# A change to a kernel

A Trainium2 kernel in raw Bass. Each change is traced through the code before it is run; then its result is given, and at the end why.

## The kernel

This version passes the check below. Parts that the changes do not touch are left out, as marked.

~~~python
import concourse.bass as bass
from concourse import mybir
from concourse.alu_op_type import AluOpType as ALU
from contextlib import ExitStack
def bass_preln_gnn(
    nc: bass.Bass,
    x: bass.AP,
    src: bass.AP,
    dst: bass.AP,
    edge_attr: bass.AP,
    msg_w1: bass.AP,
    msg_b1: bass.AP,
# ... lines 13 to 19 left out
):
    f32 = mybir.dt.float32
    bf16 = mybir.dt.bfloat16
    i32 = mybir.dt.int32
    ACT = mybir.ActivationFunctionType
    AX = mybir.AxisListType
    NODES, D = x.shape
    EDGES, DE = edge_attr.shape
    EPS = 1e-5
    P = 128
    T = 16
    GN = P * T
    C = 4
    GE = P * C
# ... lines 34 to 40 stand in the diff
    FAR = 1 << 20
    SQD = float(D) ** 0.5
    NT = T + 2 * C
    LN = 12
    SB = 10
    SW = EDGES // SB
    FLAT = 4 * SW + (4 + SB) * GE + 2
    assert SW * SB == EDGES
    ctx = ExitStack()
    with ctx:
        def sb(name, shape, dt=f32):
            return ctx.enter_context(nc.sbuf_tensor(name, shape, dt))
        def ps(name):
            return ctx.enter_context(nc.psum_tensor(name, [P, 512], f32))
        def sem(name):
            return ctx.enter_context(nc.semaphore(name))
        mask_dram = nc.dram_tensor("mask_dram", [G, GE], bf16, kind="Internal").ap()
        src_sorted = nc.dram_tensor("src_sorted", [EDGES, 1], i32, kind="Internal").ap()
        dst_sorted = nc.dram_tensor("dst_sorted", [EDGES, 1], i32, kind="Internal").ap()
        erow_dram = nc.dram_tensor("erow_dram", [G * GE, D], f32, kind="Internal").ap()
        attr_sorted = nc.dram_tensor("attr_sorted", [EDGES, DE], f32, kind="Internal").ap()
        W1a, W1b = sb("W1a", [D, D]), sb("W1b", [DE, D])
# ... lines 63 to 79 stand in the diff
        mask = [sb(f"mask{s}", [P, GE], bf16) for s in range(2)]
# ... lines 81 to 87 stand in the diff
        st_q, st_dd, st_v = sb("st_q", [P, NT]), sb("st_dd", [P, NT]), sb("st_v", [P, NT])
        st_root, st_r = sb("st_root", [P, NT]), sb("st_r", [P, NT])
        mean = [sb(f"mean{s}", [P, NT]) for s in range(2)]
        rstd = [sb(f"rstd{s}", [P, NT]) for s in range(2)]
        shift = [sb(f"shift{s}", [P, NT]) for s in range(2)]
        DEXT = FLAT - GE - 2
        dext = flat[0:G, DEXT:DEXT + GE + 2].bitcast(i32)
        d_prev, d_cur, d_next = dext[:, 0:GE], dext[:, 1:GE + 1], dext[:, 2:GE + 2]
        srow = ueT[0:G, :, :].rearrange("g c p -> g (c p)").bitcast(i32)
        gidx = sb("gidx", [G, 1], i32)
        bound = sb("bound", [G, 1])
        lastg = sb("lastg", [G, 1])
        far_flag = sb("far_flag", [G, 1])
        sf, df, wf = hsT[0:G, :], hdT[0:G, :], zT[0:G, :]
        same_next, bad = mT[0:G, :], preT[0:G, :]
# ... lines 103 to 110 stand in the diff
        bP = [ps("bP0"), ps("bP1")]
# ... lines 112 to 122 stand in the diff
        s_idc, s_bad = sem("s_idc"), sem("s_bad")
        s_sorted_keys = sem("s_sorted_keys")
        s_flag_ps, s_flag = sem("s_flag_ps"), sem("s_flag")
        s_mrow, s_idf, s_idx_ps, s_idx = sem("s_mrow"), sem("s_idf"), sem("s_idx_ps"), sem("s_idx")
        s_w2t_ps, s_w2t, s_v_ps, s_v = sem("s_w2t_ps"), sem("s_w2t"), sem("s_v_ps"), sem("s_v")
        s_ln = sem("s_ln")
        s_root = sem("s_root")
# ... lines 130 to 136 stand in the diff
        v_run, v_pree, v_out, v_oute = sem("v_run"), sem("v_pree"), sem("v_out"), sem("v_oute")
        v_init = sem("v_init")
        r_blk, r_step, r_rank, r_row, r_scat, r_dma = (sem(n) for n in ("r_blk", "r_step", "r_rank", "r_row", "r_scat", "r_dma"))
        r_iota, r_col = sem("r_iota"), sem("r_col")
        s_gi, s_oi = sem("s_gi"), sem("s_oi")
        dst_blk = flat[0:G, 0:SW].bitcast(i32)
        pos_blk = flat[0:G, SW:2 * SW]
        cmp_a, cmp_b = flat[0:G, 2 * SW:3 * SW], flat[0:G, 3 * SW:4 * SW]
        base_f = 4 * SW
        own = flat[0:G, base_f:base_f + GE]
        own_b = flat[0:G, base_f + GE:base_f + 2 * GE]
        part = flat[0:G, base_f + 2 * GE:base_f + 2 * GE + SB * GE].rearrange("p (b c) -> p b c", b=SB)
        rank = flat[0:G, base_f + (2 + SB) * GE:base_f + (3 + SB) * GE].bitcast(i32)
        attr_row = cmp_a[:, 0:DE]
# ... lines 151 to 156 stand in the diff
            return t[bass.ds(base, GE), :].rearrange("(p c) d -> p c d", c=C)
        def col(v):
            return v.rearrange("(n a) -> n a", a=1)
        block = ctx.enter_context(nc.Block())
        @block.sync
        def _(sp):
            def load_x(base, s):
                sp.dma_start(xin[s][:, :, :], node_rows(x, base)).then_inc(s_x[s], 16)
            def load_keys(d):
                mid = bass.AP(tensor=d.tensor, offset=d.offset + GE - 1, ap=[[GE, LAST - 1], [1, GE + 2]])
                sp.dma_start(dext[1:LAST, :], mid).then_inc(s_dext, 16)
                sp.dma_start(dext[0:1, 1:GE + 2], d[0:GE + 1].rearrange("(a n) -> a n", a=1)).then_inc(s_dext, 16)
                sp.dma_start(dext[LAST:G, 0:GE + 1], d[EDGE_LAST - 1:EDGES].rearrange("(a n) -> a n", a=1)).then_inc(s_dext, 16)
            def load_src(v):
                sp.dma_start(srow[0:LAST, :], v[0:LAST * GE].rearrange("(g n) -> g n", n=GE)).then_inc(s_srow, 16)
                sp.dma_start(srow[LAST:G, :], v[EDGE_LAST:EDGES].rearrange("(g n) -> g n", n=GE)).then_inc(s_srow, 16)
            sp.wait_ge(s_fill, 2)
            load_keys(dst)
            load_x(0, 0)
# ... lines 176 to 184 stand in the diff
                for b in range(SB):
                    if b:
                        sp.wait_ge(r_step, 4 * GE * b)
                    sp.dma_start(dst_blk, dst[b * SW:(b + 1) * SW].partition_broadcast(G)).then_inc(r_blk, 16)
                sp.wait_ge(r_rank, 1)
                def attr_column(c):
                    rest = edge_attr[0:LAST * GE, :].rearrange("(g n) d -> g n d", n=GE)[:, c, :]
                    sp.dma_start(attr_row[0:LAST, :], rest).then_inc(r_row, 16)
                    sp.dma_start(attr_row[LAST:G, :], edge_attr[bass.ds(c + EDGE_LAST, 1), :]).then_inc(r_row, 16)
# ... lines 194 to 197 left out
                sp.wait_ge(r_scat, GE * 48)
# ... lines 199 to 208 left out
            def load_edges(g, base, s):
                m = mask_dram[bass.ds(g, 1), :].rearrange("a n -> (a n)")
                sp.dma_start(mask[s][:, :], m.partition_broadcast(P)).then_inc(s_ea[s], 16)
                with sp.If(unsorted != 0):
                    sp.dma_start(ea[s][:, :, :], attr_rows(attr_sorted, base)).then_inc(s_ea[s], 16)
                with sp.If(unsorted == 0):
# ... lines 215 to 247 stand in the diff
            pool.memset(ident[:, :], 0.0).then_inc(s_ident, 1)
            pool.memset(ones[:, :], 1.0).then_inc(s_ident, 1)
            pool.wait_ge(s_ident, 2)
            pool.affine_select(out=ident[:, :], in_=ident[:, :], compare_op=ALU.not_equal, fill=1.0,
                               base=0, pattern=[[-1, P]], channel_multiplier=1).then_inc(s_ident, 1)
            pool.wait_ge(s_ident, 3)
            pool.wait_ge(s_flag, 1)
            unsorted = pool.value_load(flags[0:1, 0:1])
# ... lines 256 to 262 stand in the diff
                with pool.Fori(0, GE) as c:
                    pool.wait_ge(r_row, (c + 1) * 32)
                    pool.tensor_copy(rank_col, rank[:, bass.ds(c, 1)]).then_inc(r_col, 1)
                    pool.tensor_copy(src_col, srow[:, bass.ds(c, 1)]).then_inc(r_col, 1)
                    pool.tensor_copy(dst_col, dext[:, bass.ds(c + 1, 1)]).then_inc(r_col, 1)
                    pool.wait_ge(r_col, 3 * (c + 1))
                    carry_wait()
                    off = bass.IndirectOffsetOnAxis(rank_col, 0)
                    pool.indirect_dma_start(attr_sorted, off, attr_row, None).then_inc(r_scat, 16)
# ... lines 272 to 289 stand in the diff
                carry_wait()
# ... lines 291 to 372 stand in the diff
            act.wait_ge(s_w2t_ps, 1)
            nc.scalar.activation(W2T[:, :], bM[:, 0:D], ACT.Copy).then_inc(s_w2t, 1)
            act.wait_ge(s_v_ps, 1)
            nc.scalar.activation(V[:, :], bE[:, 0:D], ACT.Copy).then_inc(s_v, 1)
            nc.scalar.activation(vb[:, :], bE[:, D:D + 1], ACT.Copy).then_inc(s_v, 1)
            act.wait_ge(s_v, 2)
            act.wait_ge(s_w, 160)
# ... lines 380 to 385 left out
            act.wait_ge(s_ln, LN)
            norm_edges(0, 0, range(2 * C))
            def evac_u(g, k):
# ... lines 389 to 395 stand in the diff
                nc.scalar.activation(eaT[:, :], bM[0:DE, :], ACT.Copy).then_inc(a_ea, 1)
                act.wait_ge(p_hs, g + 1)
                relu_scaled(hsT[:, :], bT[0][:, :]).then_inc(a_hs, 1)
                evac_u(g, 0)
                act.wait_ge(p_hT, Q * g + 3)
                relu_scaled(hT[0][:, :], bT[1][:, :]).then_inc(a_hT, 1)
                act.wait_ge(p_z, g + 1)
                nc.scalar.activation(zT[:, :], bP[1][:, :], ACT.Relu, bias=b1[:, 0:1]).then_inc(a_z, 1)
                evac_u(g, 1)
                act.wait_ge(p_hd, g + 1)
                relu_scaled(hdT[:, :], bT[0][:, :]).then_inc(a_hd, 1)
                act.wait_ge(p_m, g + 1)
                wait(act, v_run, g)
                nc.scalar.activation(mT[:, :].rearrange("d (p c) -> d c p", c=C),
                                     bM[:, :].rearrange("d (c p) -> d c p", c=C), ACT.Identity,
                                     bias=vb[:, 0:1]).then_inc(a_m, 1)
                if more:
                    root(g + 1)
                act.wait_ge(p_hT, Q * g + 4)
                relu_scaled(hT[1][:, :], bT[1][:, :]).then_inc(a_hT, 1)
                evac_u(g, 2)
                act.wait_ge(v_pree, g + 1)
                nc.scalar.activation(ueT[:, :, :].rearrange("d c p -> d (c p)"), preT[:, :], ACT.Relu,
# ... lines 419 to 443 stand in the diff
            nc.vector.tensor_tensor(out=bad[:, :], in0=d_cur, in1=d_next, op=ALU.is_gt).then_inc(s_idc, 1)
            dve.wait_ge(s_idc, 1)
            nc.vector.reduce_sum(bad_sum[:, 0:1], bad[:, :], axis=AX.X).then_inc(s_bad, 1)
            dve.wait_ge(s_flag_ps, 1)
            nc.vector.tensor_copy(flags[0:1, 0:1], bE[0:1, 0:1]).then_inc(s_flag, 1)
            dve.wait_ge(s_flag, 1)
# ... lines 450 to 460 stand in the diff
                        nc.vector.tensor_scalar(cmp_a, dst_blk, df[:, bass.ds(c, 1)], 32768.0, ALU.subtract, ALU.mult).then_inc(r_step, 1)
                        dve.wait_ge(r_step, n + 1)
                        nc.vector.scalar_tensor_tensor(out=cmp_b, in0=cmp_a, scalar=own_b[:, bass.ds(c, 1)], in1=pos_blk,
                                                       op0=ALU.subtract, op1=ALU.add).then_inc(r_step, 1)
# ... lines 465 to 467 left out
                        nc.vector.reduce_sum(part[:, b, bass.ds(c, 1)], cmp_a, axis=AX.X).then_inc(r_step, 1)
                    count_column(0)
                    with dve.Fori(1, GE) as c:
# ... lines 471 to 477 stand in the diff
            V_ = nc.vector
            V_.tensor_tensor(out=mrow[:, :], in0=d_cur, in1=d_prev, op=ALU.is_equal).then_inc(s_mrow, 1)
            V_.tensor_tensor(out=same_next[:, :], in0=d_cur, in1=d_next, op=ALU.is_equal).then_inc(s_idc, 1)
            V_.tensor_copy(df[:, :], d_cur).then_inc(s_idf, 1)
            V_.tensor_copy(sf[:, :], srow[:, :]).then_inc(s_idf, 1)
            V_.tensor_scalar(bound[:, :], gidx[:, :], float(GN), float(GN), ALU.mult, ALU.add).then_inc(s_idc, 1)
            V_.tensor_scalar(lastg[:, :], gidx[:, :], float(LAST), float(FAR), ALU.is_equal, ALU.mult).then_inc(s_idc, 1)
            dve.wait_ge(s_idc, 4)
            V_.tensor_scalar(bound[:, :], bound[:, :], float(NODE_LAST), lastg[:, 0:1], ALU.min, ALU.add).then_inc(s_idc, 1)
            dve.wait_ge(s_idf, 2)
            V_.scalar_tensor_tensor(out=wf[:, :], in0=same_next[:, :], scalar=float(FAR), in1=df[:, :],
                                    op0=ALU.mult, op1=ALU.add).then_inc(s_idf, 1)
            dve.wait_ge(s_idc, 5)
            V_.tensor_scalar(bad[:, :], df[:, :], bound[:, 0:1], None, ALU.is_ge).then_inc(s_idc, 1)
            dve.wait_ge(s_idc, 6)
            V_.reduce_sum(bad_sum[:, 1:2], bad[:, :], axis=AX.X).then_inc(s_bad, 1)
            for n, (t, bank) in enumerate(((src_idx, bT[0]), (dst_idx, bT[1]), (out_idx, bP[0]))):
                dve.wait_ge(s_idx_ps, n + 1)
                V_.tensor_copy(t[:, :, :].rearrange("p g c -> p c g"),
                               bank[:, 0:C * G].rearrange("p (c g) -> p c g", c=C)).then_inc(s_idx, 1)
            dve.wait_ge(s_flag_ps, 2)
            V_.tensor_copy(flags[0:1, 1:2], bE[0:1, 256:257]).then_inc(s_flag, 1)
            def ln_variance(g, s):
# ... lines 501 to 506 left out
                V_.tensor_tensor(out=st_dd[:, :], in0=st_dif[:, :], in1=st_dif[:, :], op=ALU.mult).then_inc(s_ln, 1)
                dve.wait_ge(s_ln, n + 3)
                V_.tensor_scalar(mean[s][:, :], st_sum[:, :], 0.5, None, ALU.mult).then_inc(s_ln, 1)
                dve.wait_ge(s_ln, n + 4)
                V_.scalar_tensor_tensor(out=st_v[:, :], in0=st_dd[:, :], scalar=float(D) / 4, in1=st_q[:, :],
                                        op0=ALU.mult, op1=ALU.add).then_inc(s_ln, 1)
                dve.wait_ge(s_ln, n + 6)
                V_.tensor_scalar(st_v[:, :], st_v[:, :], float(D) * EPS, None, ALU.add).then_inc(s_ln, 1)
            def ln_rstd(g, s):
                n = LN * g + 7
                dve.wait_ge(s_root, g + 1)
                V_.reciprocal(st_r[:, :], st_root[:, :]).then_inc(s_ln, 1)
                dve.wait_ge(s_ln, n + 1)
                V_.scalar_tensor_tensor(out=st_dd[:, :], in0=st_r[:, :], scalar=-0.5, in1=st_r[:, :],
                                        op0=ALU.mult, op1=ALU.mult).then_inc(s_ln, 1)
                dve.wait_ge(s_ln, n + 2)
                V_.tensor_tensor(out=st_q[:, :], in0=st_dd[:, :], in1=st_v[:, :], op=ALU.mult).then_inc(s_ln, 1)
                dve.wait_ge(s_ln, n + 3)
                V_.scalar_tensor_tensor(out=rstd[s][:, :], in0=st_q[:, :], scalar=1.5, in1=st_r[:, :],
                                        op0=ALU.add, op1=ALU.mult).then_inc(s_ln, 1)
# ... lines 527 to 538 stand in the diff
            stats(0, range(T, NT)).then_inc(s_tiles_stats, 1)
            ln_variance(0, 0)
# ... lines 541 to 597 stand in the diff
            pe.wait_ge(s_ident, 3)
            pe.wait_ge(s_bad, 1)
            mm(bE[0:1, 0:1], bad_sum[:, 0:1], ones[0:G, 0:1], start=True, stop=True).then_inc(s_flag_ps, 1)
            pe.wait_ge(s_w, 160)
            nc.tensor.transpose(bM[:, 0:D], W2[:, :], ident[:, :]).then_inc(s_w2t_ps, 1)
            pe.wait_ge(s_w2t, 1)
            pe.wait_ge(s_flag, 1)
            mm(bE[:, 0:D], W2T[:, :], U1b[:, :], start=True, stop=True)
            mm(bE[:, D:D + 1], U1b[:, :], b2[:, 0:1], start=True, stop=True).then_inc(s_v_ps, 1)
            pe.wait_ge(s_idf, 3)
            for t, bank in ((sf, bT[0]), (df, bT[1]), (wf, bP[0])):
                for c in range(C):
                    last = nc.tensor.transpose(bank[:, c * G:(c + 1) * G],
                                               t[:, :].rearrange("g (p c) -> g c p", c=C)[:, c, :], ident[0:G, 0:G])
                last.then_inc(s_idx_ps, 1)
            pe.wait_ge(s_bad, 2)
            pe.wait_ge(s_v, 2)
            mm(bE[0:1, 256:257], bad_sum[:, 1:2], ones[0:G, 0:1], start=True, stop=True).then_inc(s_flag_ps, 1)
            def transpose4(bank, tiles, width=P):
                for k, t in enumerate(tiles):
                    last = nc.tensor.transpose(bank[0:width, k * P:(k + 1) * P], t, ident[:, :])
                return last
            def quarter(s, q):
                return [y[s][:, k, :] for k in range(4 * q, 4 * q + 4)]
# ... lines 622 to 638 stand in the diff
                pe.wait_ge(s_ye, 2 * g + 1)
                pe.wait_ge(a_hT, Q * g + 1)
                transpose4(bT[0], [ys[s][:, c, :] for c in range(C)]).then_inc(p_hs, 1)
                wait(pe, a_u, Q * g)
                update(g, 0, hT[0])
                pe.wait_ge(s_y, Q * g + 3)
                pe.wait_ge(a_hT, Q * g + 2)
                transpose4(bT[1], quarter(s, 2)).then_inc(p_hT, 1)
                pe.wait_ge(a_hs, g + 1)
                mm(bP[1][:, :], W1a[:, :], hsT[:, :], start=True, stop=False)
                pe.wait_ge(a_ea, g + 1)
                mm(bP[1][:, :], W1b[:, :], eaT[:, :], start=False, stop=True).then_inc(p_z, 1)
                pe.wait_ge(a_u, Q * g + 1)
                update(g, 1, hT[1])
                pe.wait_ge(s_ye, 2 * g + 2)
                transpose4(bT[0], [yd[s][:, c, :] for c in range(C)]).then_inc(p_hd, 1)
# ... lines 655 to 661 stand in the diff
                pe.wait_ge(s_y, Q * g + 4)
                pe.wait_ge(a_hT, Q * g + 3)
# ... lines 664 to 690 stand in the diff
    import numpy as _np
    import concourse.bacc as _bacc
# ... lines 693 to 705 left out
~~~

## The check

Each version is built for the chip and then run in the instruction-level simulator with its race detector on. The run must end, and the outputs must be finite and agree with the reference within bounds. A version can fail by a data race, a semaphore race, a deadlock, NaN or inf, wrong values, a read of memory that it has not written, or a refusal by the build. The simulator fills memory that was never written with NaN and refuses most reads of bytes that still belong to an earlier tile.

## Change 1, to the kernel above

~~~diff
--- before.py
+++ after.py
@@ -34,7 +34,8 @@
     Q = T // 4
     G = -(-NODES // GN)
     LAST = G - 1
-    assert G == -(-EDGES // GE)
+    R = 4
+    assert G == -(-EDGES // GE) and LAST % R == 0
     NODE_LAST = NODES - GN
     EDGE_LAST = EDGES - GE
     CARRY_LAST = EDGE_LAST - 1 - (LAST - 1) * GE
@@ -63,17 +64,20 @@
         W2, W2T, U1b, V = sb("W2", [D, D]), sb("W2T", [D, D]), sb("U1b", [D, D]), sb("V", [D, D])
         U1a, U2 = sb("U1a", [D, D]), sb("U2", [D, D])
         b1, b2, c1, vb = sb("b1", [D, 1]), sb("b2", [D, 1]), sb("c1", [D, 1]), sb("vb", [D, 1])
-        c2 = sb("c2", [P, D])
+        c2 = sb("c2", [3, D])
+        c2_hi, c2_mid, c2_lo = (sb(n, [3, D], bf16) for n in ("c2_hi", "c2_mid", "c2_lo"))
+        c2_rest, c2_rest2, c2_sum, c2_sum2 = (sb(n, [3, D]) for n in ("c2_rest", "c2_rest2", "c2_sum", "c2_sum2"))
+        c2_parts = sb("c2_parts", [3, 4, D], bf16)
+        ones3 = sb("ones3", [3, P], bf16)
         ident = sb("ident", [P, P])
         ones = sb("ones", [P, 1])
-        pad = sb("pad", [1, 1])
-        xin = [sb(f"xin{s}", [P, T, D]) for s in range(2)]
+        pad = sb("pad", [1, 2])
+        xin = [sb(f"xin{s}", [P, T, D]) for s in range(R)]
         y = [sb(f"y{s}", [P, T, D]) for s in range(2)]
-        xo = [sb(f"xo{s}", [P, T, D]) for s in range(2)]
         hT = [sb(f"hT{s}", [D, 512]) for s in range(2)]
         uT = [sb(f"uT{q}", [D, 4, P]) for q in range(Q)]
         xs = [sb(f"xs{s}", [P, C, D]) for s in range(2)]
-        xd = [sb(f"xd{s}", [P, C, D]) for s in range(2)]
+        xd = [sb(f"xd{s}", [P, C, D]) for s in range(R)]
         ys = [sb(f"ys{s}", [P, C, D]) for s in range(2)]
         yd = [sb(f"yd{s}", [P, C, D]) for s in range(2)]
         ea = [sb(f"ea{s}", [P, C, DE]) for s in range(2)]
@@ -81,7 +85,6 @@
         run = [sb(f"run{s}", [D, GE]) for s in range(2)]
         hsT, hdT, eaT = sb("hsT", [D, GE]), sb("hdT", [D, GE]), sb("eaT", [DE, GE])
         zT, mT, preT, ueT = sb("zT", [D, GE]), sb("mT", [D, GE]), sb("preT", [D, GE]), sb("ueT", [D, C, P])
-        erow = [sb(f"erow{s}", [P, C, D]) for s in range(2)]
         flat = sb("flat", [G, FLAT])
         st = sb("st", [P, NT, 6])
         st_sum, st_dif = sb("st_sum", [P, NT]), sb("st_dif", [P, NT])
@@ -103,8 +106,8 @@
         bad_sum = sb("bad_sum", [G, 2])
         mrow = sb("mrow", [G, GE], bf16)
         src_idx, dst_idx, out_idx = (sb(n, [P, G, C], i32) for n in ("src_idx", "dst_idx", "out_idx"))
-        g_idx = [sb(f"g_idx{s}", [P, 2, C], i32) for s in range(2)]
-        o_idx = [sb(f"o_idx{s}", [P, C], i32) for s in range(2)]
+        g_idx = [sb(f"g_idx{s}", [P, 2, C], i32) for s in range(R)]
+        o_idx = [sb(f"o_idx{s}", [P, C], i32) for s in range(R)]
         rank_col, src_col, dst_col = (o_idx[0][0:G, n:n + 1] for n in range(3))
         flags = sb("flags", [1, 2], i32)
         bT = [ps("bT0"), ps("bT1")]
@@ -112,11 +115,11 @@
         PB = [0, 0, 0, 1]
         bO = [ps("bO0"), ps("bO1")]
         bM, bE = ps("bM"), ps("bE")
-        s_x = [sem(f"s_x{s}") for s in range(2)]
+        s_x = [sem(f"s_x{s}") for s in range(R)]
         s_ea = [sem(f"s_ea{s}") for s in range(2)]
         s_src = [sem(f"s_src{s}") for s in range(2)]
-        s_store = [sem(f"s_store{s}") for s in range(2)]
-        s_erow = [sem(f"s_erow{s}") for s in range(2)]
+        s_store = [sem(f"s_store{s}") for s in range(R)]
+        s_erow = [sem(f"s_erow{s}") for s in range(R)]
         s_scat, s_back = sem("s_scat"), sem("s_back")
         s_w, s_dext, s_srow, s_mstore = sem("s_w"), sem("s_dext"), sem("s_srow"), sem("s_mstore")
         s_fill, s_ident, s_iota = sem("s_fill"), sem("s_ident"), sem("s_iota")
@@ -130,7 +133,7 @@
         s_tiles_stats = sem("s_tiles_stats")
         s_y = sem("s_y")
         s_ye = sem("s_ye")
-        s_xo, s_rows = sem("s_xo"), sem("s_rows")
+        s_c2 = sem("s_c2")
         p_hT, p_ea, p_hs, p_hd = sem("p_hT"), sem("p_ea"), sem("p_hs"), sem("p_hd")
         p_pre, p_z, p_m, p_pree, p_out, p_oute = (sem(n) for n in ("p_pre", "p_z", "p_m", "p_pree", "p_out", "p_oute"))
         a_hT, a_ea, a_hs, a_hd, a_u, a_z, a_m, a_ue = (sem(n) for n in ("a_hT", "a_ea", "a_hs", "a_hd", "a_u", "a_z", "a_m", "a_ue"))
@@ -151,6 +154,8 @@
         def wait(eng, s, count):
             if not (isinstance(count, int) and count <= 0):
                 eng.wait_ge(s, count)
+        def filled(i, k, slots):
+            return (R // slots) * i + k // slots + 1
         def node_rows(t, base):
             return t[bass.ds(base, GN), :].rearrange("(p t) d -> p t d", t=T)
         def attr_rows(t, base):
@@ -176,9 +181,10 @@
             load_src(src)
             for t, v in ((W1a, msg_w1[0:D, :]), (W1b, msg_w1[D:D + DE, :]), (W2, msg_w2), (U1a, upd_w1[0:D, :]),
                          (U1b, upd_w1[D:2 * D, :]), (U2, upd_w2), (b1, col(msg_b1)), (b2, col(msg_b2)),
-                         (c1, col(upd_b1)), (c2, upd_b2.partition_broadcast(P))):
+                         (c1, col(upd_b1)), (c2, upd_b2.partition_broadcast(3))):
                 sp.dma_start(t[:, :], v).then_inc(s_w, 16)
             load_x(GN, 1)
+            load_x(2 * GN, 2)
             sp.wait_ge(s_flag, 1)
             unsorted = sp.value_load(flags[0:1, 0:1])
             with sp.If(unsorted != 0):
@@ -215,33 +221,36 @@
                     sp.dma_start(ea[s][:, :, :], attr_rows(edge_attr, base)).then_inc(s_ea[s], 16)
             load_edges(0, 0, 0)
             load_edges(1, GE, 1)
-            def step(g, s, nbase, ebase):
-                if nbase is not None:
-                    sp.wait_ge(s_y, Q * (g + 1))
-                    sp.wait_ge(s_xo, g + 1)
-                    load_x(nbase, s)
+            def step(i, k):
+                g = R * i + k
+                static = isinstance(g, int)
+                if not static or g + 3 <= LAST:
+                    if not static or g > 0:
+                        sp.wait_ge(s_store[(k - 1) % R], 16 * filled(i, k - 1, R))
+                    load_x(NODE_LAST if static and g + 3 == LAST else (g + 3) * GN, (k + 3) % R)
+                if not static or g + 2 <= LAST:
                     sp.wait_ge(p_ea, g + 1)
                     sp.wait_ge(v_run, g + 1)
-                    load_edges(g + 2, ebase, s)
+                    load_edges(g + 2, EDGE_LAST if static and g + 2 == LAST else (g + 2) * GE, k % 2)
                 sp.wait_ge(v_out, Q * (g + 1))
-                if isinstance(g, int) and g == LAST:
-                    sp.wait_ge(s_store[1 - s], 16 * (LAST // 2))
-                    sp.dma_start(node_rows(out, NODE_LAST), xo[s][:, :, :]).then_inc(s_store[s], 16)
-                else:
-                    sp.dma_start(node_rows(out, g * GN), xo[s][:, :, :]).then_inc(s_store[s], 16)
-            with sp.Fori(0, LAST // 2 - 1) as i:
-                for s in range(2):
-                    g = 2 * i + s
-                    step(g, s, (g + 2) * GN, (g + 2) * GE)
-            step(LAST - 2, 0, NODE_LAST, EDGE_LAST)
-            step(LAST - 1, 1, None, None)
-            step(LAST, 0, None, None)
-            sp.wait_ge(s_store[0], 16 * (LAST // 2 + 1))
-            sp.wait_ge(s_store[1], 16 * (LAST // 2))
+                if static and g == LAST:
+                    sp.wait_ge(s_store[(k - 1) % R], 16 * filled(i, k - 1, R))
+                sp.dma_start(node_rows(out, NODE_LAST if static and g == LAST else g * GN),
+                             xin[k % R][:, :, :]).then_inc(s_store[k % R], 16)
+            for k in range(R):
+                step(0, k)
+            with sp.Fori(1, LAST // R - 1) as i:
+                for k in range(R):
+                    step(i, k)
+            for k in range(R):
+                step(LAST // R - 1, k)
+            step(LAST // R, 0)
+            for k in range(R):
+                sp.wait_ge(s_store[k], 16 * (LAST // R + (k == 0)))
         @block.gpsimd
         def _(pool):
-            def carry_wait():
-                pool.tensor_tensor(out=pad[:, :], in0=ident[0:1, 0:1], in1=ident[0:1, 0:1], op=ALU.add)
+            def carry_wait(n=0):
+                pool.tensor_tensor(out=pad[:, n:n + 1], in0=ident[0:1, 0:1], in1=ident[0:1, 0:1], op=ALU.add)
             pool.memset(dext[:, 0:1], -1).then_inc(s_fill, 1)
             pool.memset(dext[:, GE + 1:GE + 2], FAR).then_inc(s_fill, 1)
             pool.iota(gidx[:, :], pattern=[[0, 1]], base=0, channel_multiplier=1).then_inc(s_iota, 1)
@@ -256,7 +265,7 @@
             with pool.If(unsorted != 0):
                 pool.iota(pos_blk, pattern=[[1, SW]], base=0, channel_multiplier=0,
                           allow_small_or_imprecise_dtypes=True).then_inc(r_iota, 1)
-                pool.iota(own[0:G, :], pattern=[[1, GE]], base=0, channel_multiplier=GE,
+                pool.iota(own, pattern=[[1, GE]], base=0, channel_multiplier=0,
                           allow_small_or_imprecise_dtypes=True).then_inc(r_iota, 1)
                 pool.wait_ge(r_rank, 1)
                 pool.wait_ge(s_srow, 32)
@@ -272,18 +281,18 @@
                     pool.indirect_dma_start(src_sorted, off, src_col, None).then_inc(r_scat, 16)
                     pool.indirect_dma_start(dst_sorted, off, dst_col, None).then_inc(r_scat, 16)
                     pool.wait_ge(r_scat, (c + 1) * 48)
-                    carry_wait()
+                    carry_wait(1)
             pool.wait_ge(s_flag, 2)
             late = pool.value_load(flags[0:1, 1:2])
             pool.wait_ge(s_idx, 3)
-            def indices(g, s):
-                pool.tensor_copy(g_idx[s][:, 0, :], src_idx[:, g, :]).then_inc(s_gi, 1)
-                pool.tensor_copy(g_idx[s][:, 1, :], dst_idx[:, g, :]).then_inc(s_gi, 1)
-            def gather(s):
-                for n, t in enumerate((xs[s], xd[s])):
+            def indices(g, r):
+                pool.tensor_copy(g_idx[r][:, 0, :], src_idx[:, g, :]).then_inc(s_gi, 1)
+                pool.tensor_copy(g_idx[r][:, 1, :], dst_idx[:, g, :]).then_inc(s_gi, 1)
+            def gather(s, r):
+                for n, t in enumerate((xs[s], xd[r])):
                     for c in range(C):
                         pool.indirect_dma_start(t[:, c, :], None, x,
-                                                bass.IndirectOffsetOnAxis(g_idx[s][:, n, c:c + 1], 0)).then_inc(s_src[s], 16)
+                                                bass.IndirectOffsetOnAxis(g_idx[r][:, n, c:c + 1], 0)).then_inc(s_src[s], 16)
             def row_indices(g, s):
                 pool.tensor_copy(o_idx[s][:, :], out_idx[:, g, :]).then_inc(s_oi, 1)
                 pool.wait_ge(s_oi, g + 1)
@@ -291,82 +300,69 @@
             def scatter(s, done):
                 for c in range(C):
                     pool.indirect_dma_start(out, bass.IndirectOffsetOnAxis(o_idx[s][:, c:c + 1], 0),
-                                            erow[s][:, c, :], None,
+                                            xd[s][:, c, :], None,
                                             bounds_check=NODES - 1, oob_is_err=False).then_inc(done, 16)
-            def c2_rows(n):
-                return c2[:, :].rearrange("p (a d) -> p a d", a=1).to_broadcast([P, n, D])
-            def node_residual(s, n):
-                pool.wait_ge(s_x[s], 16 * n)
-                wait(pool, s_store[s], 16 * (n - 1))
-                pool.tensor_tensor(out=xo[s][:, :, :], in0=xin[s][:, :, :], in1=c2_rows(T), op=ALU.add).then_inc(s_xo, 1)
-            def edge_residual(s, n):
-                pool.wait_ge(s_src[s], 2 * C * 16 * n)
-                wait(pool, s_erow[s], C * 16 * (n - 1))
-                pool.tensor_tensor(out=erow[s][:, :, :], in0=xd[s][:, :, :], in1=c2_rows(C), op=ALU.add).then_inc(s_rows, 1)
-            pool.wait_ge(s_w, 160)
             indices(0, 0)
             indices(1, 1)
             pool.wait_ge(s_gi, 4)
-            gather(0)
-            gather(1)
-            node_residual(0, 1)
-            edge_residual(0, 1)
-            def step(g, s, gather_next, n_next, n_prev):
-                if gather_next:
-                    indices(g + 2, s)
+            gather(0, 0)
+            gather(1, 1)
+            def step(i, k):
+                g = R * i + k
+                static = isinstance(g, int)
+                if not static or g + 2 <= LAST:
+                    indices(g + 2, (k + 2) % R)
                     pool.wait_ge(s_gi, 2 * g + 6)
                     pool.wait_ge(s_ye, 2 * (g + 1))
-                    pool.wait_ge(s_rows, g + 1)
+                    if not static or g >= 2:
+                        pool.wait_ge(s_erow[(k - 2) % R], C * 16 * filled(i, k - 2, R))
                     carry_wait()
-                    gather(s)
-                if n_prev is not None:
+                    gather(k % 2, (k + 2) % R)
+                if not static or g > 0:
+                    p = (k - 1) % R
                     pool.wait_ge(v_oute, g)
-                    pool.wait_ge(s_store[1 - s], 16 * n_prev)
-                    row_indices(g - 1, 1 - s)
+                    pool.wait_ge(s_store[p], 16 * filled(i, k - 1, R))
+                    row_indices(g - 1, p)
                     with pool.If(late == 0):
-                        scatter(1 - s, s_erow[1 - s])
+                        scatter(p, s_erow[p])
                     with pool.If(late != 0):
                         for c in range(C):
                             pool.dma_start(erow_dram[bass.ds((g - 1) * GE + c * P, P), :],
-                                           erow[1 - s][:, c, :]).then_inc(s_erow[1 - s], 16)
-                if n_next is not None:
-                    node_residual(1 - s, n_next)
-                    edge_residual(1 - s, n_next)
-            step(0, 0, True, 1, None)
-            step(1, 1, True, 2, 1)
-            with pool.Fori(1, LAST // 2 - 1) as i:
-                step(2 * i, 0, True, i + 1, i)
-                step(2 * i + 1, 1, True, i + 2, i + 1)
-            step(LAST - 2, 0, True, LAST // 2, LAST // 2 - 1)
-            step(LAST - 1, 1, False, LAST // 2 + 1, LAST // 2)
-            step(LAST, 0, False, None, LAST // 2)
+                                           xd[p][:, c, :]).then_inc(s_erow[p], 16)
+            for k in range(R):
+                step(0, k)
+            with pool.Fori(1, LAST // R - 1) as i:
+                for k in range(R):
+                    step(i, k)
+            for k in range(R):
+                step(LAST // R - 1, k)
+            step(LAST // R, 0)
             pool.wait_ge(v_oute, G)
-            pool.wait_ge(s_store[0], 16 * (LAST // 2 + 1))
-            pool.wait_ge(s_store[1], 16 * (LAST // 2))
             row_indices(LAST, 0)
-            pool.wait_ge(s_erow[0], C * 16 * (LAST // 2))
-            pool.wait_ge(s_erow[1], C * 16 * (LAST // 2))
+            pool.wait_ge(s_store[0], 16 * (LAST // R + 1))
+            for k in range(R):
+                pool.wait_ge(s_erow[k], C * 16 * (LAST // R))
             scatter(0, s_scat)
             pool.wait_ge(s_scat, 16 * C)
             with pool.If(late != 0):
                 with pool.Fori(0, LAST) as g:
                     pool.tensor_copy(o_idx[0][:, :], out_idx[:, g, :]).then_inc(s_oi, 1)
                     for c in range(C):
-                        pool.dma_start(erow[0][:, c, :], erow_dram[bass.ds(g * GE + c * P, P), :]).then_inc(s_back, 16)
+                        pool.dma_start(xd[0][:, c, :], erow_dram[bass.ds(g * GE + c * P, P), :]).then_inc(s_back, 16)
                     pool.wait_ge(s_back, 16 * C * (g + 1))
                     pool.wait_ge(s_oi, G + g + 1)
                     carry_wait()
                     scatter(0, s_scat)
                     pool.wait_ge(s_scat, 16 * C * (g + 2))
-                    carry_wait()
+                    carry_wait(1)
         @block.scalar
         def _(act):
             def relu_scaled(o, i):
                 return nc.scalar.activation(o, i, ACT.Relu, scale=SQD)
-            def norm_edges(g1, s, js):
+            def norm_edges(s, r, js):
                 for j in js:
-                    t, tile, k = (xs, ys, j) if j < C else (xd, yd, j - C)
-                    last = nc.scalar.activation(tile[s][:, k, :], t[s][:, k, :], ACT.Identity,
+                    t, tile, k = (xs[s], ys, j) if j < C else (xd[r], yd, j - C)
+                    last = nc.scalar.activation(tile[s][:, k, :], t[:, k, :], ACT.Identity,
                                                 scale=rstd[s][:, T + j:T + j + 1], bias=shift[s][:, T + j:T + j + 1])
                     if k == C - 1:
                         last.then_inc(s_ye, 1)
@@ -389,7 +385,9 @@
                 act.wait_ge(p_pre, Q * g + k + 1)
                 nc.scalar.activation(uT[k][:, :, :].rearrange("d c p -> d (c p)"), bP[PB[k]][:, :], ACT.Relu,
                                      bias=c1[:, 0:1]).then_inc(a_u, 1)
-            def group(g, s, more):
+            def group(i, k):
+                g, s = R * i + k, k % 2
+                more = not isinstance(g, int) or g < LAST
                 act.wait_ge(p_hT, Q * g + 2)
                 relu_scaled(hT[1][:, :], bT[1][:, :]).then_inc(a_hT, 1)
                 act.wait_ge(p_ea, g + 1)
@@ -419,25 +417,26 @@
                                      bias=c1[:, 0:1]).then_inc(a_ue, 1)
                 if more:
                     act.wait_ge(s_ln, LN * (g + 2))
-                    norm_edges(g + 1, 1 - s, range(0, 4))
+                    norm_edges(1 - s, (k + 1) % R, range(0, 4))
                 evac_u(g, 3)
                 if more:
-                    norm_edges(g + 1, 1 - s, range(4, 8))
+                    norm_edges(1 - s, (k + 1) % R, range(4, 8))
                     act.wait_ge(p_hT, Q * g + 5)
                     relu_scaled(hT[0][:, :], bT[0][:, :]).then_inc(a_hT, 1)
-            group(0, 0, True)
-            group(1, 1, True)
-            with act.Fori(1, LAST // 2) as i:
-                group(2 * i, 0, True)
-                group(2 * i + 1, 1, True)
-            group(LAST, 0, False)
+            for k in range(R):
+                group(0, k)
+            with act.Fori(1, LAST // R) as i:
+                for k in range(R):
+                    group(i, k)
+            group(LAST // R, 0)
         @block.vector
         def _(dve):
             nc.vector.memset(run[1][:, :], 0.0).then_inc(v_init, 1)
-            def stats(s, js):
+            nc.vector.memset(ones3[:, :], 1.0).then_inc(v_init, 1)
+            def stats(r, js):
                 for j in js:
-                    t, k = (xin, j) if j < T else (xs, j - T) if j < T + C else (xd, j - T - C)
-                    last = nc.vector.bn_stats(st[:, j, :], t[s][:, k, :])
+                    t, k = (xin[r], j) if j < T else (xs[r % 2], j - T) if j < T + C else (xd[r], j - T - C)
+                    last = nc.vector.bn_stats(st[:, j, :], t[:, k, :])
                 return last
             dve.wait_ge(s_dext, 48)
             dve.wait_ge(s_fill, 2)
@@ -450,11 +449,16 @@
             unsorted = dve.value_load(flags[0:1, 0:1])
             with dve.If(unsorted != 0):
                 dve.wait_ge(r_iota, 2)
+                dve.wait_ge(s_iota, 1)
                 nc.vector.tensor_copy(df[:, :], d_cur).then_inc(r_dma, 1)
+                nc.vector.tensor_scalar(bound[:, :], gidx[:, :], float(GE), float(EDGE_LAST), ALU.mult, ALU.min).then_inc(r_dma, 1)
+                dve.wait_ge(r_dma, 2)
+                nc.vector.tensor_scalar(own, own, bound[:, 0:1], None, ALU.add).then_inc(r_dma, 1)
+                dve.wait_ge(r_dma, 3)
                 for b in range(SB):
                     dve.wait_ge(r_blk, 16 * (b + 1))
                     nc.vector.tensor_scalar(own_b, own, float(b * SW), None, ALU.subtract).then_inc(r_dma, 1)
-                    dve.wait_ge(r_dma, b + 2)
+                    dve.wait_ge(r_dma, b + 4)
                     def count_column(c):
                         n = c * 4 + b * 4 * GE
                         wait(dve, r_step, n)
@@ -471,7 +475,7 @@
                         count_column(c)
                     dve.wait_ge(r_step, (b + 1) * 4 * GE)
                 nc.vector.reduce_sum(own_b, part.rearrange("p b c -> p c b"), axis=AX.X).then_inc(r_dma, 1)
-                dve.wait_ge(r_dma, SB + 2)
+                dve.wait_ge(r_dma, SB + 4)
                 nc.vector.tensor_copy(rank, own_b).then_inc(r_rank, 1)
             dve.wait_ge(s_sorted_keys, 1)
             dve.wait_ge(s_iota, 1)
@@ -527,12 +531,34 @@
                 dve.wait_ge(s_ln, n + 4)
                 V_.scalar_tensor_tensor(out=shift[s][:, :], in0=mean[s][:, :], scalar=-1.0, in1=rstd[s][:, :],
                                         op0=ALU.mult, op1=ALU.mult).then_inc(s_ln, 1)
-            def norm(g, s, q):
+            def norm(g, r, q):
+                s = r % 2
                 dve.wait_ge(s_ln, LN * (g + 1) - 1)
                 for k in range(4 * q, 4 * q + 4):
-                    last = V_.tensor_scalar(y[s][:, k, :], xin[s][:, k, :], mean[s][:, k:k + 1], rstd[s][:, k:k + 1],
+                    last = V_.tensor_scalar(y[s][:, k, :], xin[r][:, k, :], mean[s][:, k:k + 1], rstd[s][:, k:k + 1],
                                             ALU.subtract, ALU.mult)
                 last.then_inc(s_y, 1)
+            dve.wait_ge(s_w, 160)
+            dve.wait_ge(s_ident, 2)
+            V_.tensor_copy(c2_hi[:, :], c2[:, :]).then_inc(s_c2, 1)
+            dve.wait_ge(s_c2, 1)
+            V_.tensor_tensor(out=c2_rest[:, :], in0=c2[:, :], in1=c2_hi[:, :], op=ALU.subtract).then_inc(s_c2, 1)
+            dve.wait_ge(s_c2, 2)
+            V_.tensor_copy(c2_mid[:, :], c2_rest[:, :]).then_inc(s_c2, 1)
+            dve.wait_ge(s_c2, 3)
+            V_.tensor_tensor(out=c2_rest2[:, :], in0=c2_rest[:, :], in1=c2_mid[:, :], op=ALU.subtract).then_inc(s_c2, 1)
+            dve.wait_ge(s_c2, 4)
+            V_.tensor_copy(c2_lo[:, :], c2_rest2[:, :]).then_inc(s_c2, 1)
+            dve.wait_ge(s_ident, 3)
+            V_.tensor_scalar(c2_sum[:, :], c2_hi[:, :], ident[0:3, 0:1], None, ALU.mult).then_inc(s_c2, 1)
+            dve.wait_ge(s_c2, 6)
+            V_.scalar_tensor_tensor(out=c2_sum2[:, :], in0=c2_mid[:, :], scalar=ident[0:3, 1:2], in1=c2_sum[:, :],
+                                    op0=ALU.mult, op1=ALU.add).then_inc(s_c2, 1)
+            dve.wait_ge(s_c2, 7)
+            for n in range(4):
+                last = V_.scalar_tensor_tensor(out=c2_parts[:, n, :], in0=c2_lo[:, :], scalar=ident[0:3, 2:3],
+                                               in1=c2_sum2[:, :], op0=ALU.mult, op1=ALU.add)
+            last.then_inc(s_c2, 1)
             dve.wait_ge(s_x[0], 16)
             stats(0, range(T)).then_inc(s_tiles_stats, 1)
             dve.wait_ge(s_src[0], 2 * C * 16)
@@ -541,57 +567,56 @@
             ln_rstd(0, 0)
             for q in range(Q):
                 norm(0, 0, q)
-            def add_out(g, s, q):
+            def add_out(g, r, q):
                 dve.wait_ge(p_out, Q * g + q + 1)
-                if q == 0:
-                    dve.wait_ge(s_xo, g + 1)
-                o = xo[s][:, 4 * q:4 * q + 4, :].rearrange("p t d -> p (t d)")
+                o = xin[r][:, 4 * q:4 * q + 4, :].rearrange("p t d -> p (t d)")
                 V_.tensor_tensor(out=o, in0=bO[q % 2][:, :], in1=o, op=ALU.add).then_inc(v_out, 1)
-            def group(g, s, n, more):
+            def group(i, k):
+                g, s = R * i + k, k % 2
+                more = not isinstance(g, int) or g < LAST
                 if more:
-                    n_next = n + s
-                    dve.wait_ge(s_x[1 - s], 16 * n_next)
+                    nxt = (k + 1) % R
+                    dve.wait_ge(s_x[nxt], 16 * filled(i, k + 1, R))
                     dve.wait_ge(s_ln, LN * (g + 1))
-                    stats(1 - s, range(T)).then_inc(s_tiles_stats, 1)
-                    dve.wait_ge(s_src[1 - s], 2 * C * 16 * n_next)
-                    stats(1 - s, range(T, NT)).then_inc(s_tiles_stats, 1)
+                    stats(nxt, range(T)).then_inc(s_tiles_stats, 1)
+                    dve.wait_ge(s_src[1 - s], 2 * C * 16 * filled(i, k + 1, 2))
+                    stats(nxt, range(T, NT)).then_inc(s_tiles_stats, 1)
                     wait(dve, s_ye, 2 * g)
                     wait(dve, s_y, Q * g)
                     ln_variance(g + 1, 1 - s)
-                add_out(g, s, 0)
+                add_out(g, k % R, 0)
                 dve.wait_ge(a_m, g + 1)
                 wait(dve, v_run, g)
-                dve.wait_ge(s_ea[s], 32 * n)
+                dve.wait_ge(s_ea[s], 32 * filled(i, k, 2))
                 last_col = CARRY_LAST if isinstance(g, int) and g == LAST else GE - 1
                 V_.tensor_tensor_scan(run[s][:, :], mask[s][:, :], mT[:, :], run[1 - s][:, last_col:last_col + 1],
                                       ALU.mult, ALU.add).then_inc(v_run, 1)
                 if more:
                     ln_rstd(g + 1, 1 - s)
                     wait(dve, p_hT, Q * g)
-                    norm(g + 1, 1 - s, 0)
+                    norm(g + 1, (k + 1) % R, 0)
                 dve.wait_ge(p_pree, g + 1)
                 dve.wait_ge(v_run, g + 1)
                 wait(dve, a_ue, g)
                 V_.tensor_tensor(out=preT[:, :].rearrange("d (c p) -> d c p", c=C),
                                  in0=bP[1][:, :].rearrange("d (c p) -> d c p", c=C),
                                  in1=run[s][:, :].rearrange("d (p c) -> d c p", c=C), op=ALU.add).then_inc(v_pree, 1)
-                add_out(g, s, 1)
+                add_out(g, k % R, 1)
                 if more:
                     for q in range(1, Q):
-                        norm(g + 1, 1 - s, q)
-                add_out(g, s, 2)
+                        norm(g + 1, (k + 1) % R, q)
+                add_out(g, k % R, 2)
                 dve.wait_ge(p_oute, g + 1)
-                dve.wait_ge(s_rows, g + 1)
-                o = erow[s][:, :, :]
+                o = xd[k % R][:, :, :]
                 V_.tensor_tensor(out=o, in0=bE[:, :].rearrange("p (c d) -> p c d", c=C), in1=o, op=ALU.add).then_inc(v_oute, 1)
-                add_out(g, s, 3)
+                add_out(g, k % R, 3)
             dve.wait_ge(v_init, 1)
-            group(0, 0, 1, True)
-            group(1, 1, 1, True)
-            with dve.Fori(1, LAST // 2) as i:
-                group(2 * i, 0, i + 1, True)
-                group(2 * i + 1, 1, i + 1, True)
-            group(LAST, 0, LAST // 2 + 1, False)
+            for k in range(R):
+                group(0, k)
+            with dve.Fori(1, LAST // R) as i:
+                for k in range(R):
+                    group(i, k)
+            group(LAST // R, 0)
         @block.tensor
         def _(pe):
             mm = nc.tensor.matmul
@@ -622,17 +647,23 @@
             def update(g, k, h):
                 pe.wait_ge(a_hT, Q * g + k + 1)
                 mm(bP[PB[k]][:, :], U1a[:, :], h[:, :], start=True, stop=True).then_inc(p_pre, 1)
+            def bias(bank):
+                mm(bank[:, :], ones3[:, :], c2_parts[:, :, :].rearrange("n a d -> n (a d)"), start=True, stop=False)
             def output(bank, u):
                 for c in range(4):
-                    last = mm(bank[:, c * D:(c + 1) * D], u[:, c, :], U2[:, :], start=True, stop=True)
+                    last = mm(bank[:, c * D:(c + 1) * D], u[:, c, :], U2[:, :], start=False, stop=(c == 3))
                 return last
+            pe.wait_ge(s_c2, 8)
+            pe.wait_ge(v_init, 2)
             pe.wait_ge(s_idx, 3)
             pe.wait_ge(s_y, 1)
             transpose4(bT[0], quarter(0, 0)).then_inc(p_hT, 1)
-            def group(g, s, n, more):
+            def group(i, k):
+                g, s = R * i + k, k % 2
+                more = not isinstance(g, int) or g < LAST
                 pe.wait_ge(s_y, Q * g + 2)
                 wait(pe, a_hT, Q * g)
-                pe.wait_ge(s_ea[s], 32 * n)
+                pe.wait_ge(s_ea[s], 32 * filled(i, k, 2))
                 wait(pe, a_m, g)
                 transpose4(bT[1], quarter(s, 1)).then_inc(p_hT, 1)
                 transpose4(bM, [ea[s][:, c, :] for c in range(C)], DE).then_inc(p_ea, 1)
@@ -655,7 +686,7 @@
                 pe.wait_ge(a_z, g + 1)
                 mm(bM[:, :], V[:, :], zT[:, :], start=True, stop=True).then_inc(p_m, 1)
                 wait(pe, v_out, Q * g)
-                pe.wait_ge(a_u, Q * g + 1)
+                bias(bO[0])
                 output(bO[0], uT[0]).then_inc(p_out, 1)
                 pe.wait_ge(a_hd, g + 1)
                 mm(bP[1][:, :], U1a[:, :], hdT[:, :], start=True, stop=True).then_inc(p_pree, 1)
@@ -664,27 +695,31 @@
                 transpose4(bT[1], quarter(s, 3)).then_inc(p_hT, 1)
                 pe.wait_ge(a_u, Q * g + 2)
                 update(g, 2, hT[0])
+                bias(bO[1])
                 output(bO[1], uT[1]).then_inc(p_out, 1)
                 pe.wait_ge(v_pree, g + 1)
                 update(g, 3, hT[1])
+                pe.wait_ge(v_out, Q * g + 1)
+                bias(bO[0])
                 pe.wait_ge(a_u, Q * g + 3)
-                pe.wait_ge(v_out, Q * g + 1)
                 output(bO[0], uT[2]).then_inc(p_out, 1)
                 if more:
                     pe.wait_ge(s_y, Q * g + 5)
                     transpose4(bT[0], quarter(1 - s, 0)).then_inc(p_hT, 1)
+                wait(pe, v_oute, g)
+                bias(bE)
                 pe.wait_ge(a_ue, g + 1)
-                wait(pe, v_oute, g)
                 output(bE, ueT).then_inc(p_oute, 1)
+                pe.wait_ge(v_out, Q * g + 2)
+                bias(bO[1])
                 pe.wait_ge(a_u, Q * g + 4)
-                pe.wait_ge(v_out, Q * g + 2)
                 output(bO[1], uT[3]).then_inc(p_out, 1)
-            group(0, 0, 1, True)
-            group(1, 1, 1, True)
-            with pe.Fori(1, LAST // 2) as i:
-                group(2 * i, 0, i + 1, True)
-                group(2 * i + 1, 1, i + 1, True)
-            group(LAST, 0, LAST // 2 + 1, False)
+            for k in range(R):
+                group(0, k)
+            with pe.Fori(1, LAST // R) as i:
+                for k in range(R):
+                    group(i, k)
+            group(LAST // R, 0)
 _INS = ['x', 'src', 'dst', 'edge_attr_64', 'L0_gnn_msg_w1', 'L0_gnn_msg_b1', 'L0_gnn_msg_w2', 'L0_gnn_msg_b2',
         'L0_gnn_upd_w1', 'L0_gnn_upd_b1', 'L0_gnn_upd_w2', 'L0_gnn_upd_b2']
 def kernel(**inputs):
~~~

### Trace

1. The diff in order.
 - Constants: R = 4 and an assert on LAST % R.
 - c2 shrinks to [3, D]. New c2_hi/mid/lo, c2_rest*, c2_sum*, c2_parts and ones3; pad gets two columns.
 - xin, xd, g_idx and o_idx go to 4 slots; xo and erow are gone.
 - s_x, s_store and s_erow go to 4 slots; s_xo and s_rows go, s_c2 is new; `filled` is added.
 - SP: loads run 3 groups ahead, stores leave from xin.
 - Pool: residual adds removed, xd is scattered, own is an iota without channel term.
 - ACT: xd is indexed by r.
 - DVE: own offset, bf16 split of c2, adds in place into xin and xd.
 - PE: `bias(bank)` opens bO[0], bO[1] and bE, and `output` uses start=False. One a_u wait goes, others move.

2. Space. With D = 128, xin grows 16 KiB and xo frees 16 KiB; xd grows 4 KiB and erow frees 4 KiB. The c2 helpers add 768 + 2048 + 1024 + 256 bytes, the index slots about 100. Growth is about 4.1 KiB. If LAST = 48 and SW = 2500 (consistent with GN 2048, GE 512), flat is 68,680 bytes and the whole near 188,000 of about 212,992. It fits. NODES and EDGES themselves are not printed, so the assert cannot be evaluated exactly; 48 % 4 = 0 would satisfy it.

3. Does `filled` count right? It is (R // slots) * i + k // slots + 1. For i = 2, k = 0, `filled(i, k - 1, R)` is 2 - 1 + 1 = 2: group 7 is slot 3's second store. For k = 3, `filled(i, k + 1, R)` is 4: group 12 is slot 0's fourth fill. For two slots, i = 2, k = 3: 4 + 1 + 1 = 6, and group 11 is the sixth of odd parity. For k = 3 next, 4 + 2 + 1 = 7: group 12 is the seventh even one. All agree.

4. xin reuse. At step g SP waits store g-1, then loads g+3 into slot (k+3) % 4, which is slot (k-1) % 4. Step 0 needs no wait: slot 3 is fresh, and groups 0, 1, 2 are preloaded. Could the load overtake a reader? Store g-1 was issued after v_out Q*g, so DVE's last add is done, and its stats and norm precede that. Trip bounds: the last Fori group is LAST-5, loading LAST-2; the static tail loads LAST-1 at LAST-4 and NODE_LAST at LAST-3, then stops. Each s_x and s_store has one DMA in flight, so no partial count can satisfy a wait.

5. In-place node add: does `add_out(g, r, q)` overwrite x before norm(g, q) reads it? p_out Q*g+q+1 follows a_u and p_pre, which follow a_hT and the transposes after s_y Q*g+q+1. Stats finished before s_ln reached the norm. Out and in1 are the same elements exactly. The removed s_xo wait guarded a Pool write that no longer exists. Closed.

6. xd reuse. Pool step g gathers g+2 into slot (k+2) % 4, last used by g-2. `s_erow[(k - 2) % R]` at i = 1, k = 0 is C*16*1: group 2 is slot 2's first scatter, issued in step 3. Static skip holds for g = 0, 1 only. At k = 2, slot 0, i = 0 the wait is C*16*1, group 0, issued in step 1. No cycle, since scatter g-2 precedes in program order. xs, still two slots, is released by s_ye 2(g+1), with DVE stats earlier through s_ln.

7. DVE writes xd[k] in place: has ACT read it? ACT's yd norm raises s_ye to 2g+2, PE waits for it before p_hd, then a_hd, p_pree, v_pree, a_ue and p_oute follow. DVE waits p_oute g+1. Ordered.

8. Index slots. `indices(g + 2, ...)` writes before the s_erow wait. The gather of g-2 that read this g_idx slot was waited by DVE through s_src before v_oute g-1, and Pool waited that in step g-1. o_idx[p] for g-1 was last read by scatter g-5, whose s_erow was waited in step g-3. Final `row_indices(LAST, 0)` follows step LAST-2's wait on group LAST-4. The tail waits 16*C*(LAST // R) per slot: groups 0..LAST-1 give exactly LAST/4 each. LAST itself uses slot 0, matching xd[0].

9. DRAM out order. scatter(g-1) waits store g-1; earlier stores were waited in earlier steps. The last store covers NODE_LAST on, while `bound` keeps non-late scatters below NODE_LAST; it waits store LAST-1. Final scatter waits slot 0 at 16*(LAST // R + 1). Closed.

10. Sorting branch. Old own was the column plus g*GE; new own is the column plus min(gidx*GE, EDGE_LAST), which matches where dext, srow and attr_row load row LAST. DVE waits r_iota 2 and s_iota 1; r_dma goes df 1, bound 2, own 3, own_b b+4, reduce SB+4. Waits agree. Overlapping rows get equal ranks but equal data, in different columns and hence separate waited DMAs. Later rewriting of bound follows these waits.

11. The c2 split. DVE waits s_w 160 (ten loads still). s_c2: hi 1, rest 2, mid 3, rest2 4, lo 5, sum 6, sum2 7, parts 8. Each read follows its wait; lo is covered by 6. ident rows 0..2, columns 0..2 are the identity after s_ident 3. So part rows are hi, mid, lo, each exact in bf16. With ones3 the K = 3 product is their sum on every partition, nearly fp32 c2. ones3 is the second v_init; PE waits 2 and s_c2 8. DVE's v_init 1 is met by its own first memset, in FIFO order.

12. PSUM. `bias` with start=True writes all 512 columns of its bank in all quadrants: the Trainium skill's page "PSUM — Partial Sum Buffer" says this clears and then sets the bits, so the four start=False matmuls add. No second start falls in that bank before the output finishes. Is `stop=(c == 3)` enough for a read of other columns? That page says last_mm has no effect on the chip; p_out rides on the last matmul, and "TensorE: Matmul & The Clock Gate" has matmuls complete in order.

13. Bank reuse by the earlier bias. First bO[0] and bO[1] follow v_out Q*g; second bO[0] follows Q*g+1, second bO[1] Q*g+2. bE follows v_oute g. For g = 0, bE[0:1, 256:257] was read by DVE before its norms; PE has waited s_y 5, raised later on that FIFO engine, and s_v 2 covers ACT. The removed `a_u Q*g+1` before output(bO[0], uT[0]) is already waited before `update(g, 1, hT[1])`. No new wait precedes its own producer.

14. Weighing: counts, slots and operands all close. The riskiest new access is the load of xin four groups on, into bytes that a store reads; the s_store[(k - 1) % R] wait closes it. Remaining doubt is how the checker treats the mixed bf16/fp32 group with column-sliced stop, and the unprinted sizes. A pass is forecast.

Verdict before the run: it passes the check (chance of passing: 84 in 100).

### Result

The version passed the check.

## Why change 1 passed

A near version failed with a data race:

~~~text
RaceCondition: Single-core race (core 0)
WRITE(g_idx0) without proper synchronization with prior op READ(g_idx0) that updates s_src0 to 16, but this WRITE only waited on s_src0 >= 0.
Prior Instruction I-558 :  PL DMACopy out=[dt.float32@xs0_set:[[512, 128], [1, 128]]] in=[dt.float32@in_x_dram_set:[[128, 100000], [1, 128]], dt.int32@g_idx0_set:[[8, 128], [1, 1]], R[Pool_last_index_556]] queue=qPoolDynamic mode=Copy oob_is_err=True cce_op=AluOpType.bypass single_packet=False ant_dge_precooked=False  update:S[s_src0]+=16
Current Instruction I-604 :  PL TensorCopy out=[dt.int32@g_idx0_set:[[8, 128], [1, 4]]] in=[dt.int32@src_idx_set+8:[[196, 128], [1, 4]]]  update:S[s_gi]++1
~~~

From that version to this one (the hunks that bear on the fault; 4 others are left out):

~~~diff
--- before.py
+++ after.py
@@ -107,5 +107,5 @@
         mrow = sb("mrow", [G, GE], bf16)
         src_idx, dst_idx, out_idx = (sb(n, [P, G, C], i32) for n in ("src_idx", "dst_idx", "out_idx"))
-        g_idx = [sb(f"g_idx{s}", [P, 2, C], i32) for s in range(2)]
+        g_idx = [sb(f"g_idx{s}", [P, 2, C], i32) for s in range(R)]
         o_idx = [sb(f"o_idx{s}", [P, C], i32) for s in range(R)]
         rank_col, src_col, dst_col = (o_idx[0][0:G, n:n + 1] for n in range(3))
@@ -286,12 +286,12 @@
             late = pool.value_load(flags[0:1, 1:2])
             pool.wait_ge(s_idx, 3)
-            def indices(g, s):
-                pool.tensor_copy(g_idx[s][:, 0, :], src_idx[:, g, :]).then_inc(s_gi, 1)
-                pool.tensor_copy(g_idx[s][:, 1, :], dst_idx[:, g, :]).then_inc(s_gi, 1)
+            def indices(g, r):
+                pool.tensor_copy(g_idx[r][:, 0, :], src_idx[:, g, :]).then_inc(s_gi, 1)
+                pool.tensor_copy(g_idx[r][:, 1, :], dst_idx[:, g, :]).then_inc(s_gi, 1)
             def gather(s, r):
                 for n, t in enumerate((xs[s], xd[r])):
                     for c in range(C):
                         pool.indirect_dma_start(t[:, c, :], None, x,
-                                                bass.IndirectOffsetOnAxis(g_idx[s][:, n, c:c + 1], 0)).then_inc(s_src[s], 16)
+                                                bass.IndirectOffsetOnAxis(g_idx[r][:, n, c:c + 1], 0)).then_inc(s_src[s], 16)
             def row_indices(g, s):
                 pool.tensor_copy(o_idx[s][:, :], out_idx[:, g, :]).then_inc(s_oi, 1)
@@ -312,5 +312,5 @@
                 static = isinstance(g, int)
                 if not static or g + 2 <= LAST:
-                    indices(g + 2, k % 2)
+                    indices(g + 2, (k + 2) % R)
                     pool.wait_ge(s_gi, 2 * g + 6)
                     pool.wait_ge(s_ye, 2 * (g + 1))
~~~

The easiest place to break was the index tile that an indirect gather reads. In the near version `g_idx` had two slots, and step 0 ran `indices(g + 2, k % 2)`, writing `g_idx0` for group 2. `gather(0, 0)` had been issued shortly before and might still be reading it. The message says this: I-558, which takes `s_src0` to 16, reads `g_idx0`, and I-604 rewrites it from `src_idx_set+8` having waited only on `s_src0 >= 0`. Step 0's own waits on `s_gi` (at 6) and `s_ye` (at 2) come after the copy, and the earlier `s_gi` wait at 4 covers only the index copies.

The kernel before the change wrote a two-slot `g_idx` equally early, but `edge_residual` had already waited `s_src[s]` on Pool. The change removed that block.

Here `g_idx` has R slots and the call is `indices(g + 2, (k + 2) % R)`, so steps 0 and 1 write fresh slots 2 and 3. Step 2 rewrites slot 0, after step 1 waited `v_oute` at 1. DVE raises that only after waiting `s_src[0]` at 2 * C * 16 = 128, the full count of the first eight gathers. In general step g reuses the slot of group g-2, and step g-1 waited `v_oute` at g-1.

The deciding rule comes from the message: a compute write over the index tile that a gather reads must be ordered after that gather's completion increment. The simulator pass does not settle the chip; not run.

The trace in hindsight. The forecast was right. Step 8 decided it: it ordered each `g_idx` rewrite through DVE's `s_src` wait, `v_oute` g-1 and Pool's wait in step g-1, the chain missing from the near version's first rewrite. Step 2 assumed LAST = 48 and SW = 2500; the printed shapes support the first, since 196 / 4 = 49 groups gives LAST = 48, divisible by 4. Step 14 named the `xin` load as the riskiest access, while the near run failed on the index tile. Its doubt about the mixed bf16 and fp32 accumulation group, with `stop=(c == 3)`, is settled for the checker only.

To carry over. When a change removes compute that waited on a gather's semaphore, recheck every tile that gather reads, its index tile included: find a remaining wait, direct or through another engine, before the first rewrite of each slot.
